# Moving the switch from the early to the late step sets ahead of the last row chunks, with finer per-step waits

A Trainium2 kernel in raw Bass, reviewed for correctness before it was run.

## The reference

~~~python
import numpy as np
import jax
import jax.numpy as jnp
def _softmax(x, axis=-1):
    return jax.nn.softmax(x, axis=axis)
def _gelu(x):
    return jax.nn.gelu(x, approximate=True)
def _silu(x):
    return jax.nn.silu(x)
def _sigmoid(x):
    return jax.nn.sigmoid(x)
def _layernorm(x, axis=-1, eps=1e-05):
    m = jnp.mean(x, axis=axis, keepdims=True)
    v = jnp.var(x, axis=axis, keepdims=True)
    return (x - m) / jnp.sqrt(v + eps)
def _scatter_add(tgt, idx, src, axis=0):
    return tgt.at[idx].add(src)
def _segment_sum(src, seg, n):
    return jax.ops.segment_sum(src, seg, n)
kernel_name = 'mk_gnn_resnorm_d2_gnn_r32_5aec2d'
def setup_inputs(seed: int=0):
    np.random.seed(seed)
    _w = jnp.asarray
    def _rec_inputs():
        import jax
        import jax.numpy as jnp
        _gk = jax.random.key(seed)
        x = -0.0005121 + 1.001 * jax.random.normal(jax.random.fold_in(_gk, 1), (50000, 64), jnp.float32)
        src = jax.random.randint(jax.random.fold_in(_gk, 2), (50000,), 0, 50000, jnp.int32)
        dst = jnp.minimum((50000 * jax.random.uniform(jax.random.fold_in(_gk, 3), (50000,)) ** 2.0).astype(jnp.int32), 49999)
        _o = jnp.argsort(dst, stable=True)
        src = src[_o]
        dst = dst[_o]
        edge_attr_64 = -9.77346e-05 + 0.999888 * jax.random.normal(jax.random.fold_in(_gk, 12), (50000, 64), jnp.float32)
        edge_weight = jax.random.uniform(jax.random.fold_in(_gk, 14), (50000,), jnp.float32, 0.0, 0.999999)
        return (x, src, dst, edge_attr_64, edge_weight)
    x, src, dst, edge_attr_64, edge_weight = _rec_inputs()
    def _L0_gnn_setup():
        import jax, jax.numpy as jnp
        import numpy as np
        N = 50000
        E = 25000
        D = 64
        key = jax.random.key(seed)
        k1, k2, k3, k4, k5, k6 = jax.random.split(key, 6)
        node_feats = jax.random.normal(k1, (N, D), dtype=jnp.float32)
        edge_feats = jax.random.normal(k2, (E, D), dtype=jnp.float32)
        src = jax.random.randint(k3, (E,), 0, N, dtype=jnp.int32)
        dst = jnp.sort(jax.random.randint(k4, (E,), 0, N, dtype=jnp.int32))
        lim = 1.0 / np.sqrt(D)
        W = jax.random.uniform(k5, (D, D), minval=-lim, maxval=lim, dtype=jnp.float32)
        b = jax.random.uniform(k6, (D,), minval=-lim, maxval=lim, dtype=jnp.float32)
        return {'node_feats': node_feats, 'edge_feats': edge_feats, 'src': src, 'dst': dst, 'W': W, 'b': b}
    _L0_gnn_all = _L0_gnn_setup()
    _L0_gnn_in = {k: v for k, v in _L0_gnn_all.items() if k in ('W', 'b')}
    del _L0_gnn_all
    def _L1_gnn_setup():
        import jax, jax.numpy as jnp
        import numpy as np
        N_NODES = 3125
        N_EDGES = 50000
        D_IN = 64
        D_OUT = 64
        key = jax.random.key(seed)
        k1, k2, k3, k4, k5 = jax.random.split(key, 5)
        x = jax.random.normal(k1, (N_NODES, D_IN), dtype=jnp.float32)
        edge_index = jax.random.randint(k2, (2, N_EDGES), 0, N_NODES, dtype=jnp.int64)
        edge_weight = jax.random.uniform(k3, (N_EDGES,), dtype=jnp.float32)
        W = jax.random.normal(k4, (D_OUT, D_IN), dtype=jnp.float32) / np.sqrt(D_IN)
        bias = jnp.zeros((D_OUT,), dtype=jnp.float32)
        prelu_w = jnp.array(0.25, dtype=jnp.float32)
        return {'x': x, 'edge_index': edge_index, 'edge_weight': edge_weight, 'W': W, 'bias': bias, 'prelu_w': prelu_w}
    _L1_gnn_all = _L1_gnn_setup()
    _L1_gnn_in = {k: v for k, v in _L1_gnn_all.items() if k in ('W', 'bias', 'prelu_w')}
    del _L1_gnn_all
    return {'x': x, 'src': src, 'dst': dst, 'edge_attr_64': edge_attr_64, 'edge_weight': edge_weight, 'L0_gnn_W': _L0_gnn_in['W'], 'L0_gnn_b': _L0_gnn_in['b'], 'L1_gnn_W': _L1_gnn_in['W'], 'L1_gnn_bias': _L1_gnn_in['bias'], 'L1_gnn_prelu_w': _L1_gnn_in['prelu_w']}
def reference(x, src, dst, edge_attr_64, edge_weight, L0_gnn_W, L0_gnn_b, L1_gnn_W, L1_gnn_bias, L1_gnn_prelu_w):
    import jax
    import jax.numpy as jnp
    def _L0_gnn_ref(node_feats, edge_feats, src, dst, W, b):
        import jax, jax.numpy as jnp
        import numpy as np
        N = 50000
        E = 25000
        D = 64
        m = node_feats[src] + edge_feats
        seg_max = jax.ops.segment_max(m, dst, num_segments=N)
        seg_max = jnp.where(jnp.isfinite(seg_max), seg_max, 0.0)
        ex = jnp.exp(m - seg_max[dst])
        denom = jax.ops.segment_sum(ex, dst, num_segments=N)
        a = ex / jnp.maximum(denom[dst], 1e-38)
        agg = jax.ops.segment_sum(m * a, dst, num_segments=N)
        out = jax.nn.relu(agg @ W.T + b) + node_feats
        return out
    def _L1_gnn_ref(x, edge_index, edge_weight, W, bias, prelu_w):
        import jax, jax.numpy as jnp
        import numpy as np
        N_NODES = 3125
        N_EDGES = 50000
        D_IN = 64
        D_OUT = 64
        N = x.shape[0]
        loop = jnp.arange(N, dtype=edge_index.dtype)
        src = jnp.concatenate([edge_index[0], loop])
        dst = jnp.concatenate([edge_index[1], loop])
        ew = jnp.concatenate([edge_weight, jnp.ones((N,), dtype=edge_weight.dtype)])
        deg = jax.ops.segment_sum(ew, dst, num_segments=N)
        dinv = jnp.where(deg > 0, jax.lax.rsqrt(jnp.maximum(deg, 1e-12)), 0.0)
        norm = dinv[src] * ew * dinv[dst]
        h = x @ W.T
        msg = h[src] * norm[:, None]
        out = jax.ops.segment_sum(msg, dst, num_segments=N) + bias
        return jnp.where(out > 0, out, prelu_w * out)
    edge_index = jnp.stack([src, dst])
    x = _layernorm(x + _L0_gnn_ref(x, edge_attr_64, src, dst, L0_gnn_W, L0_gnn_b), axis=-1)
    x = _layernorm(x + _L1_gnn_ref(x, edge_index, edge_weight, L1_gnn_W, L1_gnn_bias, L1_gnn_prelu_w), axis=-1)
    return x
_drawn_inputs = setup_inputs
def setup_inputs(seed=0):
    import zlib
    import numpy as np
    out = dict(_drawn_inputs(seed))
    spreads = {'L1_gnn_bias': (0.0, 0.1)}
    factors = {}
    for name, (base, spread) in spreads.items():
        noise = np.random.default_rng([zlib.crc32(name.encode()), seed]).standard_normal(out[name].shape)
        drawn = base * np.exp(spread * noise) if base else spread * noise
        out[name] = jnp.asarray(drawn.astype(out[name].dtype))
    for name, factor in factors.items():
        out[name] = (out[name] * factor).astype(out[name].dtype)
    return out
~~~

## The kernel before

This version passed the check below.

Parts that the change does not touch are left out, as marked.

~~~python
import concourse.bass as bass
from concourse import mybir
import numpy as np
from contextlib import ExitStack
F32 = mybir.dt.float32
BF16 = mybir.dt.bfloat16
I32 = mybir.dt.int32
ALU = mybir.AluOpType
ACT = mybir.ActivationFunctionType
AX_X = mybir.AxisListType.X
N = 50000
E = 50000
D = 64
P = 128
BLK = 256
Q = 4
WIN = Q * P
NB = -(-E // BLK)
NW = -(-N // WIN)
HALF_BLOCKS = NB // 2
HALF = HALF_BLOCKS * BLK
COLS = 2 * BLK
CHUNKS = HALF_BLOCKS // 2
SETS = 2 * (-(-(NB + NW) // 8))
EARLY = CHUNKS + 1
STEPS = 4 * SETS
R = D + 1
PAD_NODE = NW * WIN - 1
TAIL_E = E - (NB - 1) * BLK
TAIL_N = N - (NW - 1) * WIN
NODES = NW * Q
BATCH = NODES // CHUNKS
WB = BATCH // Q
BIG = 1.0e38
EPS = 1e-5
def constants():
    p = np.arange(P)
    ident = np.eye(P)
    node_of = np.zeros((P, Q, P))
    node_of[:] = (Q * p[None, :] + np.arange(Q)[:, None])[None] - WIN // 2
    shift = np.zeros((P, P))
    shift[p[:64], p[:64] + 64] = 1.0
    kept = np.concatenate([ident, shift], 1)
    i = np.arange(HALF_BLOCKS)
    order = np.stack([4 * (i // 2) + i % 2, 4 * (i // 2) + 2 + i % 2])
    setup = np.zeros((P, STEPS + 4 * HALF_BLOCKS + 2 * NB + 2 + WIN))
    setup[:, :STEPS] = np.arange(STEPS)
    at = STEPS
    for h_from in range(2):
        for h_to in range(2):
            before = order[h_from][:, None] < order[h_to][None, :]
            setup[:HALF_BLOCKS, at:at + HALF_BLOCKS] = before
            at += HALF_BLOCKS
    for h in range(2):
        setup[i, at + order[h]] = 1.0
        at += NB
    for h in range(2):
        setup[:HALF_BLOCKS, at + h] = order[h]
    setup[:, at + 2:] = node_of.reshape(P, -1)
    return kept.astype(np.float32), setup.astype(np.float32)
def gnn_kernel(nc, x, src, dst, ef, ew, w0t, b0, w1t, b1, slope, kept_d, setup_d, out, rows_d, x1_d, hs_d):
    ctx = ExitStack()
    with ctx:
        def sb(name, shape, dt=F32):
            return ctx.enter_context(nc.sbuf_tensor(name, shape, dt))
        def sem(name):
            return ctx.enter_context(nc.semaphore(name))
# ... lines 68 to 99 left out
        WORK = 14420
# ... lines 101 to 108 left out
        HB = HALF_BLOCKS
# ... lines 110 to 177 left out
        bank = [ctx.enter_context(nc.psum_tensor(f"bank{i}", [P, 512], F32)) for i in range(8)]
# ... lines 179 to 185 left out
        S = {n: sem("s_" + n) for n in names}
        ph = [{n: sem(f"s_{n}_{p}") for n in "rows_ready hi mid_in mid parts_ready built mm moved added".split()} for p in (1, 3)]
        for p, k in zip(ph, (1, 3)):
            p["stored"] = [sem(f"s_rows_stored{u}_{k}") for u in range(2)]
            p["steprow"] = [sem(f"s_steprow{u}_{k}") for u in range(8)]
        s_gath = [sem(f"s_gath{u}") for u in range(4)]
# ... lines 192 to 198 left out
        s_outst = [sem(f"s_out_stored{u}") for u in range(4)]
        def held(eng):
            eng.sem_inc(S["passed"], 1)
        def first(c, ring=2):
            return isinstance(c, int) and c < ring
        def uses(u, ring=2):
            return -(-(CHUNKS - u) // ring)
        def staged(eng, *stages):
            stages = [(*st, CHUNKS)[:4] for st in stages]
            deep = max(lag for lag, _, _, _ in stages)
            head = (deep + 7) // 4
            def turn(c, r, i):
                for lag, f, ring, n in stages:
                    if not isinstance(c, int) or 0 <= c - lag < n:
                        u = (r - lag) % ring
                        f(c - lag, u, (4 // ring) * i + (r - lag - u) // ring)
            for c in range(4 * head):
                turn(c, c % 4, c // 4)
            with eng.Fori(head, CHUNKS // 4) as i:
                for r in range(4):
                    turn(4 * i + r if r else 4 * i, r, i)
            for c in range(CHUNKS // 4 * 4, max(lag + n for lag, _, _, n in stages)):
                turn(c, c % 4, c // 4)
        def at(ap, i, n=1):
            return ap[:, bass.ds(i, n)]
        def uslot(n, v, alone):
            return bank[4 * v + n if alone else 4 + n][:, 0:Q * R].rearrange("p (q r) -> p q r", q=Q)
        def add(eng, instr, p, k, ready, sums):
            eng.wait_ge(p[ready], k + 1 - (4 * EARLY if ready == "moved" else 0))
            w = eng.value_load(at(wtab[0:1, :], k), min_val=0, max_val=NW - 1)
            cols = R if p is ph[0] else D
            a = acc[:, bass.ds(w, 1), :, 0:cols].rearrange("p w q r -> p (w q) r")
            if not (isinstance(k, int) and k == 0):
                eng.wait_ge(p["added"], k)
            instr.tensor_tensor(a, a, sums[:, :, 0:cols], ALU.add).then_inc(p["added"], 1)
        def load_step(eng, p, k, n, v):
            if isinstance(k, int) and k == STEPS - 1:
                j = NB
            else:
                held(eng)
                j = eng.value_load(at(jtab[0:1, :], k), min_val=0, max_val=NB - 1)
            eng.dma_start(steprow[:, 4 * v + n, :, :, :].rearrange("p t s r -> p (t s r)"),
                          rows_d[bass.ds(j * P, P), :]).then_inc(p["steprow"][4 * v + n], 16)
        def load_set(eng, p):
            def f(s, v, i):
                if not (isinstance(s, int) and s >= CHUNKS):
                    eng.wait_ge(p["stored"][v], 16 * (i + 1))
                    held(eng)
                for n in range(4):
                    if not first(s):
                        eng.wait_ge(p["mm"], 4 * s + n - 7)
                    load_step(eng, p, 4 * s + n, n, v)
            return f
        def blocks_of(v, h, lo=0):
            base = h * HALF + lo
            full = HB if base + HB * BLK <= E else HB - 1
            main = v[base:base + full * BLK].rearrange("(i j) -> i j", j=BLK)
            rest = v[base + full * BLK:min(E, base + HB * BLK)] if full < HB else None
            return full, main, rest
        def win_view(a, b):
            return a[bass.ds(b * WB * WIN, WB * WIN), :].rearrange("(w p q) f -> p w (q f)", p=P, q=Q)
        def own_view(a, b):
            return a.rearrange("(p n) f -> p n f", p=P)[:, bass.ds(BATCH * b, BATCH), :]
        LAST = (CHUNKS - 1) * WB * WIN
        def full_windows(a):
            return a[LAST:LAST + (WB - 1) * WIN, :].rearrange("(w p q) f -> p w (q f)", p=P, q=Q)
        def short_window(a):
            return a[LAST + (WB - 1) * WIN:N, :].rearrange("(p q) f -> p (q f)", q=Q)
        block = ctx.enter_context(nc.Block())
        @block.sync
        def _(sp):
            sp.dma_start(kept[:, :], kept_d).then_inc(S["consts_d"], 16)
            sp.dma_start(setc, setup_d).then_inc(S["consts_d"], 16)
            sp.wait_ge(S["pads"], 1)
            for nm, v, lo, s in (("srci", src, 0, "nat_s"), ("dsti", dst, 0, "nat_d"), ("nxti", dst, 1, "nat_d"),
                                 ("ew", ew, 0, "nat_w")):
                for h in range(2):
                    full, main, rest = blocks_of(v, h, lo)
                    sp.dma_start(nat[nm][0:full, h * BLK:(h + 1) * BLK], main).then_inc(S[s], 16)
                    if rest is not None:
                        n = rest.shape[0]
                        sp.dma_start(nat[nm][full:full + 1, h * BLK:h * BLK + n],
                                     rest.rearrange("(a n) -> a n", a=1)).then_inc(S[s], 16)
            rows97 = 2 * CHUNKS - 1
            r = E - rows97 * COLS
            sp.dma_start(curi[0:rows97, :], dst[0:rows97 * COLS].rearrange("(a n) -> a n", n=COLS)).then_inc(S["flags_d"], 16)
            sp.dma_start(curi[rows97:rows97 + 1, 0:r],
                         dst[rows97 * COLS:E].rearrange("(a n) -> a n", a=1)).then_inc(S["flags_d"], 16)
            sp.dma_start(prei[0:1, 1:COLS], dst[0:COLS - 1].rearrange("(a n) -> a n", a=1)).then_inc(S["flags_d"], 16)
            sp.dma_start(prei[1:rows97, :],
                         dst[COLS - 1:rows97 * COLS - 1].rearrange("(a n) -> a n", n=COLS)).then_inc(S["flags_d"], 16)
            sp.dma_start(prei[rows97:rows97 + 1, 0:r],
                         dst[rows97 * COLS - 1:E - 1].rearrange("(a n) -> a n", a=1)).then_inc(S["flags_d"], 16)
            sp.dma_start(fpi[1:HB, 0:1], dst[BLK - 1:BLK - 1 + (HB - 1) * BLK].rearrange("(a n) -> a n", n=BLK)[:, 0:1], allow_slow_non_contiguous=True).then_inc(S["misc_d"], 16)
            sp.dma_start(fpi[0:HB, 1:2], dst.rearrange("(a n) -> a n", n=1)[HALF - 1:HALF + (HB - 1) * BLK:BLK, :], allow_slow_non_contiguous=True).then_inc(S["misc_d"], 16)
            sp.dma_start(n0i, dst[HALF - 1:HALF].rearrange("(a n) -> a n", a=1).broadcast_to([P, 1])).then_inc(S["misc_d"], 16)
            for t, d in ((w0, w0t), (w1, w1t)):
                for h in range(2):
                    sp.dma_start(t[h * D:(h + 1) * D, h * D:(h + 1) * D], d).then_inc(S["weights_d"], 16)
            sp.dma_start(b0r[:, 0:D], b0.rearrange("(a n) -> a n", a=1).broadcast_to([P, D])).then_inc(S["weights_d"], 16)
            sp.dma_start(b1r[:, :], b1.rearrange("(a n) -> a n", a=1).broadcast_to([P, D])).then_inc(S["weights_d"], 16)
            sp.dma_start(slo[:, :], slope.broadcast_to([P, 1])).then_inc(S["weights_d"], 16)
            def load_idx(c, u, table):
                sp.dma_start(idx_now[u][:, :], at(table[:, :], 8 * c, 8)).then_inc(s_idx[u], 16)
            def load_ef(c, u, i):
                if not first(c, 4):
                    sp.wait_ge(S["tr"], c - 3)
                for h in range(2):
                    d = g1[u].rearrange("p (n h f) -> p n h f", n=4, h=2)[:, :, h, :]
                    if isinstance(c, int) and c == CHUNKS - 1 and h == 1:
                        r0 = (NB - 2) * BLK
                        sp.dma_start(d[:, 0:2, :], ef[r0:r0 + BLK, :].rearrange("(n p) f -> p n f", p=P)).then_inc(s_ef[u], 16)
                        sp.dma_start(d[0:TAIL_E, 2:3, :].rearrange("p t f -> p (t f)"), ef[r0 + BLK:E, :]).then_inc(s_ef[u], 16)
                    else:
                        sp.dma_start(d, ef[bass.ds(c * COLS + h * HALF, COLS), :].rearrange("(n p) f -> p n f", p=P)).then_inc(s_ef[u], 16)
                if isinstance(c, int) and c == 0:
                    sp.wait_ge(S["sources"], 1)
                load_idx(c, u, idx)
            def store_rows(p, tiles):
                def f(c, u, i):
                    sp.wait_ge(p["parts_ready"], c + 1)
                    dview = rows_d[bass.ds(c * 4 * P, 4 * P), :].rearrange("(j p) f -> p j f", p=P)
                    sp.dma_start(dview, tiles[u].rearrange("p (j f) -> p j f", j=4)).then_inc(p["stored"][u], 16)
                return f
            def late_sets(p):
                with sp.Fori(EARLY // 2, SETS // 2) as i:
                    for v in range(2):
                        for n in (0, 2):
                            sp.wait_ge(p["mm"], 8 * i + 4 * v + n - 7)
                            load_step(sp, p, 8 * i + 4 * v + n, n, v)
            def wait_tables(c, u, i):
                if isinstance(c, int) and c == 0:
                    sp.wait_ge(S["tables"], 1)
            staged(sp, (7, store_rows(ph[0], parts_w), 2), (0, load_ef, 4), (8, wait_tables, 2), (8, load_set(sp, ph[0]), 2, EARLY))
            sp.wait_ge(S["fix_row"], 1)
            sp.dma_start(rows_d[NB * P:(NB + 1) * P, :], fixrow[:, :, :, :].rearrange("p t s r -> p (t s r)")).then_inc(S["fix_store"], 16)
            late_sets(ph[0])
            def load_x(b, u, i):
                if not first(b, 4):
                    sp.wait_ge(S["z"], b - 3)
                tv = xin[u].rearrange("p (w f) -> p w f", w=WB)
                if isinstance(b, int) and b == CHUNKS - 1:
                    sp.dma_start(tv[:, 0:WB - 1, :], full_windows(x)).then_inc(s_xin[u], 16)
                    sp.dma_start(tv[0:TAIL_N // Q, WB - 1, :], short_window(x)).then_inc(s_xin[u], 16)
                else:
                    sp.dma_start(tv, win_view(x, b)).then_inc(s_xin[u], 16)
            def store_x1(b, u, i):
                sp.wait_ge(S["x1m"], b + 1)
                sp.dma_start(own_view(x1_d, b), x1s[u].rearrange("p (n f) -> p n f", f=D)).then_inc(s_x1st[u], 16)
            def store_h(b, u, i):
                sp.wait_ge(S["hs_out"], b + 1)
                sp.dma_start(own_view(hs_d, b), hst[u].rearrange("p (n f) -> p n f", f=D)).then_inc(s_hsst[u], 16)
            sp.wait_ge(ph[0]["added"], STEPS)
            staged(sp, (8, store_x1, 4), (11, store_h, 2), (0, load_x, 4))
            def next_idx(c, u, i):
                if not first(c, 4):
                    sp.wait_ge(ph[1]["hi"], c - 3)
                load_idx(c, u, idx_h)
            staged(sp, (5, store_rows(ph[1], parts3_w), 2), (0, next_idx, 4), (6, load_set(sp, ph[1]), 2, EARLY))
            late_sets(ph[1])
            for u in range(4):
                sp.wait_ge(s_x1st[u], 16 * uses(u, 4))
            sp.wait_ge(ph[1]["added"], 4 * EARLY)
            def load_x1(b, u, i):
                if not first(b, 4):
                    sp.wait_ge(S["o_x"], b - 3)
                sp.dma_start(xin[u].rearrange("p (n f) -> p n f", f=D), own_view(x1_d, b)).then_inc(s_x1in[u], 16)
            def store_out(b, u, i):
                sp.wait_ge(S["o_out"], b + 1)
                tv = x1s[u].rearrange("p (w f) -> p w f", w=WB)
                if isinstance(b, int) and b == CHUNKS - 1:
                    sp.dma_start(full_windows(out), tv[:, 0:WB - 1, :]).then_inc(s_outst[u], 16)
                    sp.dma_start(short_window(out), tv[0:TAIL_N // Q, WB - 1, :]).then_inc(s_outst[u], 16)
# ... lines 372 to 374 left out
            for u in range(4):
                sp.wait_ge(s_outst[u], 16 * (uses(u, 4) + (1 if u == (CHUNKS - 1) % 4 else 0)))
        @block.gpsimd
        def _(pool):
            def gather1(c, u, i):
                pool.wait_ge(s_idx[u], 16 * (i + 1))
                pool.wait_ge(s_ef[u], 32 * (i + 1) + (16 if isinstance(c, int) and c == CHUNKS - 1 else 0))
                held(pool)
                for h in range(2):
                    for b in range(2):
# ... lines 385 to 391 left out
            def late_adds(p):
                with pool.Fori(EARLY // 2, SETS // 2) as i:
                    for v in range(2):
                        for n in range(4):
# ... lines 396 to 411 left out
            for u in range(2):
                pool.wait_ge(s_hsst[u], 16 * uses(u))
            def gather3(c, u, i):
                pool.wait_ge(s_idx[u], 16 * (uses(u, 4) + i + 1))
                held(pool)
                for n in range(8):
                    nc.gpsimd.indirect_dma_start(g3[u][:, n * D:(n + 1) * D], None, hs_d[:, :],
# ... lines 419 to 435 left out
        def _(act):
# ... lines 437 to 458 left out
                act.wait_ge(S["relu_ready"], c + 1)
                nc.scalar.activation(dec[u], dec[u], ACT.Exp, scale=-1.0)
                nc.scalar.activation(ex[u], ex[u], ACT.Exp, scale=-1.0).then_inc(S["exp_ready"], 1)
            def high_part(p, r, t, u, c):
                act.wait_ge(p["rows_ready"], c + 1)
                nc.scalar.activation(t[u][:, :, 0, :], r[u][:, :, :], ACT.Copy).then_inc(p["hi"], 1)
            def middle_part(p, r, t):
                def f(c, u, i):
                    act.wait_ge(p["mid_in"], c + 1)
                    nc.scalar.activation(t[u][:, :, 1, :], r[u][:, :, :], ACT.Copy).then_inc(p["mid"], 1)
                return f
            def mask_rows(c, u, i):
                act.wait_ge(S["w_ready"], c + 1)
                if not first(c):
                    act.wait_ge(ph[0]["stored"][u], 16 * i)
                held(act)
                for h in range(2):
                    for b in range(2):
                        for t in range(2):
                            o = ((2 * b + t) * 2 + h) * D
                            nc.scalar.activation(rows[u][:, (2 * h + b) * 2 + t, 0:D], q_p[:, o:o + D], ACT.Copy,
                                                 scale=at(emit[:, t, h, :], 2 * c + b))
                    last = nc.scalar.activation(rows[u].rearrange("p (h b t) r -> p h b t r", h=2, b=2)[:, h, :, :, D],
                                                ewe[:, :, h, bass.ds(2 * c, 2)].rearrange("p t b -> p b t"), ACT.Copy)
                last.then_inc(ph[0]["rows_ready"], 1)
                high_part(ph[0], rows, parts, u, c)
            def capture(c, u, i):
                act.wait_ge(S["sum_ready"], c + 1)
                held(act)
                col = act.value_load(at(captab[0:1, :], c), min_val=0, max_val=COLS - 1)
                nc.scalar.activation(cap[:, bass.ds(c, 1), :].rearrange("p c a -> p a c"), msa[u][:, :, bass.ds(1 + col, 1)], ACT.Copy).then_inc(S["captured"], 1)
            staged(act, (2, recip, 2), (1, exps, 2), (4, middle_part(ph[0], rows, parts), 2), (0, copy_m, 2), (3, mask_rows, 2), (1, capture, 2))
            act.wait_ge(S["fix_q"], 1)
            nc.scalar.activation(fixs[:, 9:11], fixs[:, 7:9], ACT.Exp).then_inc(S["fix_a"], 1)
            def late_moves(p):
                act.wait_ge(p["added"], 4 * EARLY)
                cols = R if p is ph[0] else D
                for v in range(2):
                    for n in (1, 3):
                        load_step(act, p, 4 * (EARLY + v) + n, n, v)
                def two_sets(i, last):
                    for v in range(2):
                        for n in range(4):
                            k = 8 * i + 4 * v + n
                            act.wait_ge(p["mm"], k + 1)
                            act.wait_ge(p["added"], k - 7)
                            nc.scalar.activation(moved[:, 4 * v + n, :, 0:cols], uslot(n, v, True)[:, :, 0:cols], ACT.Copy).then_inc(p["moved"], 1)
                            if n % 2 and not last:
                                load_step(act, p, k + 8, n, v)
                with act.Fori(EARLY // 2, SETS // 2 - 2) as i:
                    two_sets(i, False)
                act.wait_ge(S["fix_store"], 16)
                two_sets(SETS // 2 - 2, False)
                two_sets(SETS // 2 - 1, True)
            late_moves(ph[0])
            nc.scalar.preload_act_table_set("sqrt_and_others")
            act.wait_ge(S["deg_max"], 1)
            nc.scalar.activation(dinv[:, :], dinv[:, :], ACT.Sqrt).then_inc(S["dinv_sqrt"], 1)
            def square(cen, sum2, done):
                def f(b, u, i):
                    act.wait_ge(S[cen], b + 1)
                    if not first(b):
                        act.wait_ge(S[sum2], b - 1)
                    held(act)
                    nc.scalar.activation(sq[u].rearrange("p (n f) -> p n f", f=D), accn[:, bass.ds(8 * b, 8), 0:D], ACT.Square).then_inc(S[done], 1)
                return f
            def deviation(var_ready, done):
                def f(b, u, i):
                    act.wait_ge(S[var_ready], b + 1)
                    held(act)
                    nc.scalar.activation(at(rstd, 8 * b, 8), at(var, 8 * b, 8), ACT.Sqrt).then_inc(S[done], 1)
                return f
            def evac2(b, u, i):
# ... lines 532 to 535 left out
            def scale_h(b, u, i):
                act.wait_ge(S["hsp"], b + 1)
                if not first(b):
                    act.wait_ge(s_hsst[u], 16 * i)
                    act.wait_ge(S["hs_acc"], b - 1)
                held(act)
                for n in range(BATCH):
                    last = nc.scalar.activation(hst[u][:, n * D:(n + 1) * D], h_p[u][:, n * D:(n + 1) * D], ACT.Copy,
# ... lines 544 to 546 left out
            def weight_rows(c, u, i):
                act.wait_ge(s_g3[u], 128 * (i + 1))
                v, before = u % 2, 2 * i + u // 2
                if not first(c):
                    act.wait_ge(ph[1]["stored"][v], 16 * before)
                held(act)
                for h in range(2):
                    for b in range(2):
                        for t in range(2):
                            n = (2 * h + b) * 2 + t
                            last = nc.scalar.activation(rows3[v][:, n, 0:D], g3[u][:, n * D:(n + 1) * D], ACT.Copy,
                                                        scale=at(ewe[:, t, h, :], 2 * c + b))
                last.then_inc(ph[1]["rows_ready"], 1)
                high_part(ph[1], rows3, parts3, v, c)
            act.wait_ge(S["p3_clear"], 1)
            staged(act, (2, middle_part(ph[1], rows3, parts3), 2), (1, weight_rows, 4))
            late_moves(ph[1])
            act.wait_ge(ph[1]["added"], STEPS)
            held(act)
            def scale_sum(b, u, i):
                for n in range(BATCH):
# ... lines 568 to 572 left out
        def _(dve):
# ... lines 574 to 578 left out
            V = nc.vector
# ... lines 580 to 649 left out
            link(V.tensor_single_scalar(sci[:, 0:1], sci[:, 0:1], 9, ALU.arith_shift_right))
            V.tensor_copy(sc[:, 4:5], sci[:, 0:1])
            V.tensor_scalar(sc[:, 2:3], sc[:, 0:1], 1.0, None, ALU.is_ge)
            link(V.tensor_scalar(sc[:, 3:4], sc[:, 0:1], -1.0, 0.0, ALU.add, ALU.max))
            link(V.tensor_scalar(sc[:, 6:7], sc[:, 4:5], -float(WIN), 1.0, ALU.mult, ALU.add))
            link(V.tensor_tensor(sc[:, 5:6], sc[:, 6:7], sc[:, 1:2], ALU.add))
            link(V.tensor_tensor(sc[:, 5:6], sc[:, 5:6], sc[:, 2:3], ALU.mult))
            link(V.tensor_scalar(capf, kf[0:1, 0:CHUNKS + 1], -float(COLS), sc[:, 3:4], ALU.mult, ALU.add))
            link(V.tensor_scalar(capf, capf, 0.0, float(COLS - 1), ALU.max, ALU.min))
            V.tensor_copy(captab[:, :], capf)
            link(V.tensor_copy(sci[:, 1:2], sc[:, 3:4]))
            link(V.tensor_single_scalar(sci[:, 1:2], sci[:, 1:2], 9, ALU.arith_shift_right))
            V.tensor_copy(captab[:, CHUNKS:CHUNKS + 1], sci[:, 1:2])
            dve.wait_ge(S["ppe2"], 1)
            for t in range(2):
                V.scalar_tensor_tensor(rel[:, t, :], kf, -float(WIN), bank[t][:, 0:STEPS], ALU.mult, ALU.add)
            V.tensor_tensor(rowf, bank[4][0:1, 0:STEPS], kf[0:1, :], ALU.add)
            V.tensor_copy(rowj, bank[5][0:1, 0:STEPS])
            link(V.tensor_scalar(sc[:, 7:8], sc[:, 5:6], -1.0 - WIN // 2, None, ALU.add))
            V.tensor_copy(rel[0:1, 0, STEPS - 1:], sc[:, 7:8])
            V.tensor_copy(rowf[:, STEPS - 1:], sc[:, 4:5])
            link(V.memset(rowj[:, STEPS - 1:], float(NB - 1)))
            link(V.tensor_scalar(rowf, rowf, float(NW - 1), None, ALU.min))
            V.tensor_copy(wtab[:, :], rowf)
            V.tensor_copy(jtab[:, :], rowj)
            V.tensor_single_scalar(quad, idx[:, :], 2, ALU.arith_shift_right)
            V.tensor_single_scalar(win, idx[:, :], 9, ALU.arith_shift_right)
            link(V.tensor_copy(idxf, idx[:, :]))
            V.tensor_copy(quad_f, quad)
            link(V.tensor_copy(win_f, win))
            link(V.scalar_tensor_tensor(idxf, quad_f, float(NODES - Q), idxf, ALU.mult, ALU.add))
            link(V.scalar_tensor_tensor(idxf, win_f, float(Q - P * NODES), idxf, ALU.mult, ALU.add))
            link(V.tensor_copy(idx_h[:, :], idxf))
            V.memset(sc[:, 15:16], 0.0).then_inc(S["tables"], 1)
            def build(p, n):
                def f(s, v, i):
                    if n == 0 and not (isinstance(s, int) and s == 0):
                        dve.wait_ge(p["mm"], 4 * s)
                    for t in range(2):
                        last = V.tensor_scalar(onehot[:, n, t, :], node_of16[:, :], at(rel[:, t, :], 4 * s + n), None, ALU.is_equal)
                    last.then_inc(p["built"], 1)
                return f
            def add_step(p, n):
                def f(s, v, i):
                    if p is ph[0] and n == 0 and isinstance(s, int) and s == 0:
                        dve.wait_ge(S["acc_init"], 1)
                    add(dve, V, p, 4 * s + n, "mm", uslot(n, v, False))
                return f
            def steps_of(p, lag):
                return [st for n in range(4) for st in ((lag + 1, add_step(p, n), 2, EARLY), (lag, build(p, n), 2, EARLY))]
            def late_sets(p):
                with dve.Fori(EARLY, SETS) as s:
                    for n in range(4):
                        dve.wait_ge(p["mm"], 4 * s + n - 3)
                        for t in range(2):
                            last = V.tensor_scalar(onehot[:, n, t, :], node_of16[:, :], at(rel[:, t, :], 4 * s + n), None, ALU.is_equal)
                        last.then_inc(p["built"], 1)
            def after_high(p, r, t):
                def f(c, u, i):
                    dve.wait_ge(p["hi"], c + 1)
                    V.tensor_tensor(r[u][:, :, :], r[u][:, :, :], t[u][:, :, 0, :], ALU.subtract).then_inc(p["mid_in"], 1)
                return f
            def low_part(p, r, t):
                def f(c, u, i):
                    dve.wait_ge(p["mid"], c + 1)
                    V.tensor_tensor(t[u][:, :, 2, :], r[u][:, :, :], t[u][:, :, 1, :], ALU.subtract).then_inc(p["parts_ready"], 1)
                return f
            def scan_max(c, u, i):
                dve.wait_ge(S["m_ready"], c + 1)
                if not (isinstance(c, int) and c == 0):
                    dve.wait_ge(S["max_ready"], c)
                if not first(c):
                    dve.wait_ge(S["z_ready"], c - 1)
                    dve.wait_ge(S["captured"], c - 1)
# ... lines 724 to 726 left out
            def scan_sums(c, u, i):
                dve.wait_ge(S["exp_ready"], c + 1)
                if not first(c):
                    dve.wait_ge(S["rc_ready"], c - 1)
                if not (isinstance(c, int) and c == 0):
                    dve.wait_ge(S["sum_ready"], c)
                V.tensor_tensor_scan(run_den[u][:, 1:], dec[u], ex[u], run_den[1 - u][:, COLS:], ALU.mult, ALU.add).then_inc(S["den_ready"], 1)
# ... lines 734 to 767 left out
            late_sets(ph[0])
            dve.wait_ge(ph[0]["added"], STEPS)
            V.tensor_scalar(dinv[:, :], accn[:, :, D], 1.0e-12, None, ALU.max).then_inc(S["deg_max"], 1)
            V.tensor_scalar(rdin, accn[:, :, D], 0.0, None, ALU.is_gt)
# ... lines 772 to 778 left out
            def relu_x(b, u, i):
                dve.wait_ge(s_xin[u], 16 * (i + 1) + (16 if isinstance(b, int) and b == CHUNKS - 1 else 0))
                V.scalar_tensor_tensor(nodes(b), nodes(b), 0.0, xin[u].rearrange("p (n f) -> p n f", f=D), ALU.max, ALU.add).then_inc(S["z1"], 1)
            def centre(ready, summed, done):
# ... lines 783 to 810 left out
            for u in range(2):
                dve.wait_ge(s_hsst[u], 16 * uses(u))
            staged(dve, *steps_of(ph[1], 5), (2, low_part(ph[1], rows3, parts3), 2),
                   (1, after_high(ph[1], rows3, parts3), 2))
            late_sets(ph[1])
            dve.wait_ge(ph[1]["added"], STEPS)
            def negatives(b, u, i):
                dve.wait_ge(S["o_b"], b + 1)
# ... lines 819 to 826 left out
        @block.tensor
        def _(pe):
            T = nc.tensor
            pe.wait_ge(S["src_ready"], 1)
            for bk, nm in ((2, "src"), (0, "dst"), (1, "nxt"), (3, "ew")):
                if nm == "dst":
                    last.then_inc(S["ppe0"], 1)
                    pe.wait_ge(S["cst16"], 1)
                for t in range(2):
                    for h in range(2):
                        o = (t * 2 + h) * HB
                        last = T.matmul(bank[bk][:, o:o + HB], nat[nm][:, h * BLK + t * P:h * BLK + (t + 1) * P], ident[0:HB, 0:HB],
                                 start=True, stop=True)
            for h in range(2):
                for hf in range(2):
                    T.matmul(bank[4][0:HB, h:h + 1], before[:, hf, h, :], cnt[:, hf:hf + 1], start=(hf == 0), stop=(hf == 1))
            T.matmul(bank[5][0:1, 0:1], crs, one, start=True, stop=True).then_inc(S["ppe1"], 1)
            pe.wait_ge(S["cst16"], 2)
            for t in range(2):
                for h in range(2):
                    T.matmul(bank[t][:, 0:STEPS], dadj[:, h * BLK + t * P:h * BLK + (t + 1) * P], oh[:, h, :], start=(h == 0), stop=(h == 1))
            for h in range(2):
                T.matmul(bank[4][0:1, 0:STEPS], fms[:, h:h + 1], oh[:, h, :], start=(h == 0), stop=(h == 1))
            for h in range(2):
                last = T.matmul(bank[5][0:1, 0:STEPS], order[:, h:h + 1], oh[:, h, :], start=(h == 0), stop=(h == 1))
            last.then_inc(S["ppe2"], 1)
            def steps(p, s, v, i, alone):
                for n in range(4):
                    k = 4 * s + n
                    pe.wait_ge(p["steprow"][4 * v + n], 16 * (i + 1))
                    pe.wait_ge(p["built"], k + 1)
                    if alone and not (isinstance(s, int) and s < EARLY + 2):
                        pe.wait_ge(p["moved"], k - 7 - 4 * EARLY)
                    elif alone:
                        pe.wait_ge(p["added"], 4 * EARLY)
                    elif not (isinstance(s, int) and s == 0):
                        pe.wait_ge(p["added"], 4 * s)
                    u = uslot(n, v, alone)
                    cols = R if p is ph[0] else D
                    for q in range(Q):
                        for t in range(2):
                            for part in range(3):
                                last = T.matmul(u[:, q, 0:cols], onehot[:, n, t, q * P:(q + 1) * P], steprow[:, 4 * v + n, t, part, 0:cols],
                                                start=(t == 0 and part == 0), stop=(t == 1 and part == 2))
                    last.then_inc(p["mm"], 1)
            def early_sets(p):
                return lambda s, v, i: steps(p, s, v, i, False)
            def late_sets(p):
                pe.wait_ge(p["added"], 4 * EARLY)
                for v in range(2):
                    steps(p, EARLY + v, v, EARLY // 2, True)
                with pe.Fori(EARLY // 2 + 1, SETS // 2) as i:
                    steps(p, 2 * i, 0, i, True)
                    steps(p, 2 * i + 1, 1, i, True)
            def transposes(c, u4, i):
                pe.wait_ge(s_gath[u4], 128 * (i + 1))
                u = u4 % 2
                if not first(c):
                    pe.wait_ge(S["exp_ready"], c - 1)
                if not first(c, 1):
                    pe.wait_ge(S["max_ready"], c)
                sel = spread[:, bass.ds(c, 1), :].rearrange("k c m -> k (c m)")
                T.matmul(n_p[:, :], sel, starts[0:2 * CHUNKS, :], start=True, stop=True)
                for n in range(4):
                    last = T.matmul(m_p[u][:, n * P:(n + 1) * P], g1[u4][:, n * P:(n + 1) * P], ident, start=(n == 0), stop=(n == 3),
                                    is_transpose=True, skip_group_check=True)
                last.then_inc(S["tr"], 1)
            def against_max(c, u, i):
                pe.wait_ge(S["max_ready"], c + 1)
                sel = spread[:, bass.ds(c, 1), :].rearrange("k c m -> k (c m)")
                T.matmul(m_p[u][:, :], sel, minus_starts[0:2 * CHUNKS, :], start=False, stop=False, skip_group_check=True)
                T.matmul(m_p[u][:, :], nident[:, :], run_max[u][:, 0:COLS], start=False, stop=True, skip_group_check=True).then_inc(S["z_ready"], 1)
            def product(c, u, i):
                pe.wait_ge(S["q_ready"], c + 1)
                if not first(c, 1):
                    pe.wait_ge(ph[0]["rows_ready"], c)
                for b in range(2):
                    for t in range(2):
                        o = (2 * b + t) * P
                        last = T.matmul(q_p[:, o:o + P], q1[u][:, o:o + P], w0[:, :], start=True, stop=True)
                last.then_inc(S["w_ready"], 1)
            pe.wait_ge(S["sources"], 1)
            pe.wait_ge(S["tables"], 1)
            pe.wait_ge(S["weights_d"], 16 * 7)
            staged(pe, (1, against_max, 2), (0, transposes, 4), (3, product, 2), (7, early_sets(ph[0]), 2, EARLY))
            pe.wait_ge(ph[0]["added"], 4 * EARLY)
            pe.wait_ge(S["sum_ready"], CHUNKS)
            T.matmul(bank[7][:, 400:403], shift, msa[0][:, :, COLS], start=True, stop=True).then_inc(S["fix_pe"], 1)
# ... lines 915 to 917 left out
            late_sets(ph[0])
            pe.wait_ge(ph[0]["added"], STEPS)
            def transpose2(b, u4, i):
                pe.wait_ge(S["x1m"], b + 1)
# ... lines 922 to 934 left out
            pe.wait_ge(S["hs_acc"], CHUNKS)
            staged(pe, (5, early_sets(ph[1]), 2, EARLY))
            late_sets(ph[1])
def kernel(x, src, dst, edge_attr_64, edge_weight, L0_gnn_W, L0_gnn_b, L1_gnn_W, L1_gnn_bias, L1_gnn_prelu_w):
# ... lines 939 to 949 left out
    args = [nc.dram_tensor("in_" + n, a.shape, mybir.dt.from_np(a.dtype), kind="ExternalInput").ap() for n, a in arrays.items()]
    args.append(nc.dram_tensor("out_0", (N, D), F32, kind="ExternalOutput").ap())
    for n, shape in (("rows", ((NB + 1) * P, 2 * 3 * R)), ("x1", (P * NODES, D)), ("hs", (P * NODES, D))):
        args.append(nc.dram_tensor(n + "_dram", shape, BF16 if n == "rows" else F32, kind="Internal").ap())
# ... lines 954 to 957 left out
~~~

## The change

The segment-sum steps run first as early sets, interleaved with row production on half of the PSUM banks, and then as late sets on all eight banks with ScalarE moving the sums and GpSimd adding them. The change cuts `EARLY` from `CHUNKS + 1` to `CHUNKS - 7`, so more sets take the faster late path. The early waits become per step: one-hot rebuilds wait on `4 * s + n - 3` and TensorE waits on `added` at `k - 3`. `all_stored` and a `rows_ready` wait guard the late path, because it now begins from sets whose chunks used to be covered by the early path.

~~~diff
--- before.py
+++ after.py
@@ -21,9 +21,9 @@
 HALF = HALF_BLOCKS * BLK
 COLS = 2 * BLK
 CHUNKS = HALF_BLOCKS // 2
 SETS = 2 * (-(-(NB + NW) // 8))
-EARLY = CHUNKS + 1
+EARLY = CHUNKS - 7
 STEPS = 4 * SETS
 R = D + 1
 PAD_NODE = NW * WIN - 1
 TAIL_E = E - (NB - 1) * BLK
@@ -240,16 +240,18 @@
             eng.dma_start(steprow[:, 4 * v + n, :, :, :].rearrange("p t s r -> p (t s r)"),
                           rows_d[bass.ds(j * P, P), :]).then_inc(p["steprow"][4 * v + n], 16)
         def load_set(eng, p):
             def f(s, v, i):
-                if not (isinstance(s, int) and s >= CHUNKS):
-                    eng.wait_ge(p["stored"][v], 16 * (i + 1))
-                    held(eng)
+                eng.wait_ge(p["stored"][v], 16 * (i + 1))
+                held(eng)
                 for n in range(4):
                     if not first(s):
                         eng.wait_ge(p["mm"], 4 * s + n - 7)
                     load_step(eng, p, 4 * s + n, n, v)
             return f
+        def all_stored(eng, p):
+            for u in range(2):
+                eng.wait_ge(p["stored"][u], 16 * uses(u))
         def blocks_of(v, h, lo=0):
             base = h * HALF + lo
             full = HB if base + HB * BLK <= E else HB - 1
             main = v[base:base + full * BLK].rearrange("(i j) -> i j", j=BLK)
@@ -320,8 +322,9 @@
                     dview = rows_d[bass.ds(c * 4 * P, 4 * P), :].rearrange("(j p) f -> p j f", p=P)
                     sp.dma_start(dview, tiles[u].rearrange("p (j f) -> p j f", j=4)).then_inc(p["stored"][u], 16)
                 return f
             def late_sets(p):
+                all_stored(sp, p)
                 with sp.Fori(EARLY // 2, SETS // 2) as i:
                     for v in range(2):
                         for n in (0, 2):
                             sp.wait_ge(p["mm"], 8 * i + 4 * v + n - 7)
@@ -491,8 +494,9 @@
             act.wait_ge(S["fix_q"], 1)
             nc.scalar.activation(fixs[:, 9:11], fixs[:, 7:9], ACT.Exp).then_inc(S["fix_a"], 1)
             def late_moves(p):
                 act.wait_ge(p["added"], 4 * EARLY)
+                all_stored(act, p)
                 cols = R if p is ph[0] else D
                 for v in range(2):
                     for n in (1, 3):
                         load_step(act, p, 4 * (EARLY + v) + n, n, v)
@@ -682,10 +686,10 @@
             link(V.tensor_copy(idx_h[:, :], idxf))
             V.memset(sc[:, 15:16], 0.0).then_inc(S["tables"], 1)
             def build(p, n):
                 def f(s, v, i):
-                    if n == 0 and not (isinstance(s, int) and s == 0):
-                        dve.wait_ge(p["mm"], 4 * s)
+                    if not (isinstance(s, int) and s == 0):
+                        dve.wait_ge(p["mm"], 4 * s + n - 3)
                     for t in range(2):
                         last = V.tensor_scalar(onehot[:, n, t, :], node_of16[:, :], at(rel[:, t, :], 4 * s + n), None, ALU.is_equal)
                     last.then_inc(p["built"], 1)
                 return f
@@ -859,9 +863,9 @@
                         pe.wait_ge(p["moved"], k - 7 - 4 * EARLY)
                     elif alone:
                         pe.wait_ge(p["added"], 4 * EARLY)
                     elif not (isinstance(s, int) and s == 0):
-                        pe.wait_ge(p["added"], 4 * s)
+                        pe.wait_ge(p["added"], k - 3)
                     u = uslot(n, v, alone)
                     cols = R if p is ph[0] else D
                     for q in range(Q):
                         for t in range(2):
@@ -872,8 +876,9 @@
             def early_sets(p):
                 return lambda s, v, i: steps(p, s, v, i, False)
             def late_sets(p):
                 pe.wait_ge(p["added"], 4 * EARLY)
+                pe.wait_ge(p["rows_ready"], CHUNKS)
                 for v in range(2):
                     steps(p, EARLY + v, v, EARLY // 2, True)
                 with pe.Fori(EARLY // 2 + 1, SETS // 2) as i:
                     steps(p, 2 * i, 0, i, True)
~~~

## The check

The check is the build for the chip, then a run in the instruction-level simulator with its race detector on. The run must end, and the outputs must be finite and agree with the reference within bounds. The ways it can end:

A. it passes
B. a data race: two accesses to the same memory (SBUF, PSUM or DRAM) that nothing orders, a PSUM bank conflict among them
C. a semaphore race: a wait that different increments can meet, or an increment or clear that is not ordered with a wait and can change what the wait sees
D. deadlock or hang: instructions wait on each other for ever, whether the build finds the cycle, the simulator stops, or the run times out
E. NaN or inf turns up in an output or on the way
F. wrong values: finite, but they differ from the reference by more than the check allows
G. a read of memory that was never written or still holds another tile's data, or an access out of bounds
H. the build refuses the kernel: no space, an operand or instruction that the hardware rules do not allow, or a check of the builder such as low-precision accumulation
I. the chip stops the program with an error

## The review, before the run

Constants: NB = 196, NW = 98, CHUNKS = 49, SETS = 74, STEPS = 296. `EARLY` goes from 50 to 42. It stays even, so `EARLY // 2` = 21 is exact.

**Checked and found safe**
- `all_stored`: `uses(0)` = 25 and `uses(1)` = 24, which match 49 stores over two slots.
- Early one-hot reuse: `4 * s + n - 3` means step 4(s-1)+n has finished, which is the last reader of `onehot[:, n]`.
- Early PSUM reuse: bank `4 + n` was last used by step k-4, and `added >= k - 3` covers its add. DVE issues add(s-1, n) before build(s, n), so no cycle appears.
- First late loads: ScalarE waits for `added` 168. SP waits for `mm` 161 and up. Both free the right `steprow` slot.
- Banks 0 to 3 in phase 0: `rows_ready >= CHUNKS` covers `q_p`, and `sum_ready` covers the earlier chain.
- Last step: k = 295 is still a Python integer in `two_sets(SETS // 2 - 2, False)`, after the `fix_store` wait.
- The moved and added offsets use `4 * EARLY` consistently.

**Stage bounds in `staged` (least trusted)**
The limit n is tested only for integer turns: `if not isinstance(c, int) or 0 <= c - lag < n`. Inside `Fori(head, CHUNKS // 4)` every stage runs unconditionally, with c up to 4·11+3 = 47. A stage limited to `EARLY` is therefore correct only if 47 - lag < EARLY. With 50 this always held. With 42 it needs lag >= 6.

- Phase 0: SP uses lag 8 and TensorE lag 7, so both are fine. The DVE lag is in omitted lines and is presumably similar.
- Phase 1: SP `load_set` uses lag 6, so its last looped set is 41. The DVE add uses lag 6 and also ends at 41.
- Phase 1: DVE build comes from `steps_of(ph[1], 5)`, and TensorE runs `(5, early_sets(ph[1]), 2, EARLY)`. At c = 47 both run set 42, which belongs to the late path.

**Consequences in phase 1**
- The extra build raises `built` to 172. The extra TensorE set waits for `steprow` 16·22, which the late loaders of SP and ScalarE supply. Its `added` wait of 165 to 168 is also met, so it does not hang. It writes banks 4 to 7 and raises `mm` to 172, but no add consumes it.
- Both late loops then start again at set 42, with `mm` and `built` four too high throughout.
- `onehot`: DVE's late build of (42, 0) waits only for `mm >= 165`, already met. It rewrites `onehot[:, 0]` while nothing orders it against the extra step 168, released by the first build. Build (43, 0) waits for `mm >= 169`, which the extra step satisfies. It can overwrite the buffer before late step 168 reads it.
- PSUM: ScalarE's first move waits for `mm >= 169`, met by the extra step that wrote bank 4. It then reads `uslot(0, 0, True)`, bank 0. TensorE's late step 168 writes bank 0 after waiting only for `added` and already-met counts. The read and the write are unordered. The Trainium skill's PSUM page says two engines in one bank and quadrant at once is a collision.
- `steprow`: SP loads (44, 0) after `mm >= 169`, while the late repeat of step 168 still has to read slot 0.

Every late wait on `mm` or `built` for a count above 168 can pass one set early, so no later wait repairs this. Totals end at 300 against waits of at most 296, so the run would finish. Without a detector the sums would be wrong. With the race detector on, the unordered accesses are reported first. `mm` and `built` each have one incrementing engine in program order, so the fault is in the memory accesses. Indices stay in range (171 < 296), and bank 0 already holds data from earlier phases.

Chances: A 6%, B 81%, C 3%, D 4%, E 1%, F 3%, G 1%, H 1%, I 0%.

Forecast: B

## The result

The version failed with a data race.

~~~text
RaceCondition: Single-core race (core 0)
READ(onehot) without proper synchronization with prior op WRITE(onehot) which is DVE instruction #2222, but this READ is only synchronized with DVE instructions through #2221.
Prior Instruction I-11298 : DVE TensorScalarPtr out=[dt.bfloat16@onehot_set:[[4096, 128], [1, 512]]] in=[dt.bfloat16@node_of16_set:[[512, 128], [1, 512]], dt.float32@rel_set:R[DVE_tmp_11301][[592, 128], [1, 1]]] op0=AluOpType.is_equal reverse0=False op1=AluOpType.bypass reverse1=False apply_transpose=False is_tensor_scalar_addr=False is_scalar_tensor_tensor=False is_tensor_tensor_scan=False negate_second_output=False 
Current Instruction I-15183 :  PE Matmult wait:S[s_added_3]>=R[PE_tmp_15180] out=[dt.float32@bank4_set:[[512, 128], [1, 64]]] in=[dt.bfloat16@steprow_set:[[3120, 128], [1, 64]], dt.bfloat16@onehot_set:[[4096, 128], [1, 128]]] start_tensor_calc=True stop_tensor_calc=False tile_size=(128, 128) tile_position=(0, 0) 
~~~

## The repair

A later version passed the same check. Against the failing version:

~~~diff
--- before.py
+++ after.py
@@ -16,19 +16,19 @@
 Q = 4
 WIN = Q * P
 NB = -(-E // BLK)
 NW = -(-N // WIN)
 HALF_BLOCKS = NB // 2
 HALF = HALF_BLOCKS * BLK
 COLS = 2 * BLK
 CHUNKS = HALF_BLOCKS // 2
 SETS = 2 * (-(-(NB + NW) // 8))
-EARLY = CHUNKS - 7
+EARLY = CHUNKS - 5
 STEPS = 4 * SETS
 R = D + 1
 PAD_NODE = NW * WIN - 1
 TAIL_E = E - (NB - 1) * BLK
 TAIL_N = N - (NW - 1) * WIN
 NODES = NW * Q
 BATCH = NODES // CHUNKS
 WB = BATCH // Q
 BIG = 1.0e38
@@ -200,18 +200,19 @@
         def held(eng):
             eng.sem_inc(S["passed"], 1)
         def first(c, ring=2):
             return isinstance(c, int) and c < ring
         def uses(u, ring=2):
             return -(-(CHUNKS - u) // ring)
         def staged(eng, *stages):
             stages = [(*st, CHUNKS)[:4] for st in stages]
             deep = max(lag for lag, _, _, _ in stages)
+            assert all(lag + n >= CHUNKS // 4 * 4 for lag, _, _, n in stages)
             head = (deep + 7) // 4
             def turn(c, r, i):
                 for lag, f, ring, n in stages:
                     if not isinstance(c, int) or 0 <= c - lag < n:
                         u = (r - lag) % ring
                         f(c - lag, u, (4 // ring) * i + (r - lag - u) // ring)
             for c in range(4 * head):
                 turn(c, c % 4, c // 4)
             with eng.Fori(head, CHUNKS // 4) as i:
~~~

## Which parts matter

Each of these was run through the same check:

- only the part of the repair at lines 25 to 25 (from `EARLY = CHUNKS - 7`) of the failing version: passed the check
- only the part of the repair at lines 209 to 209 (from `head = (deep + 7) // 4`) of the failing version: was refused by the build ("AssertionError:  /   line 960, in kernel: gnn_kernel(nc, *args) /   line 577, in gnn_kernel: @block.vector")

## Why

**The fault.** `staged` tests a stage's limit only when the turn number is a Python integer: `if not isinstance(c, int) or 0 <= c - lag < n:`. Inside `with eng.Fori(head, CHUNKS // 4) as i:` the turn number is a loop value, so every stage runs on every trip. CHUNKS is 49, so the last looped turn is 4·11 + 3 = 47. A stage with lag L therefore runs at least up to item 47 - L, whatever its limit.

The limits were safe while `EARLY` was 50. With 42, a stage limited to `EARLY` needs a lag of at least 6. In phase 1 the DVE adds and SP's `load_set` have lag 6 and stop at set 41. The DVE builds come from `steps_of(ph[1], 5)` and TensorE runs `(5, early_sets(ph[1]), 2, EARLY)`. Both run set 42 at turn 47. Set 42 is also the first set of the late path, so it is built and multiplied twice.

**How the message arises.**
- The reader is TensorE on `bank4_set`, with a register-valued wait on `s_added_3`. On TensorE only the early path in phase 1 makes that wait from a loop value, through `pe.wait_ge(p["added"], k - 3)`. Late steps wait on `moved` or on the constant `4 * EARLY`. The read is the first matmul of extra step 168 (set 42, n = 0).
- That step waits for `steprow` slot 0, which SP's late loop loads after `all_stored(sp, p)`. The last of the 49 stores follows `parts_ready` 49, which comes from the last `low_part` on DVE. That is DVE's last instruction before its late loop, and it fits #2221.
- The next DVE instruction is the late loop's first rebuild of `onehot[:, 0, 0, :]`. It fits #2222. Its wait, `dve.wait_ge(p["mm"], 4 * s + n - 3)`, asks for 165, which says nothing about step 168. The extra step's `built` wait of 169 is met by the earlier staged build. Nothing orders the pair.

From there `mm` and `built` run four ahead, so every late wait on them for a count above 168 can pass one set early.

**The repair.** `EARLY = CHUNKS - 5` gives 44. The smallest limited lag in the printed stages is 5, and 47 - 5 = 42 is below 44. For the stages at lag 5, set 42 still runs in the looped turn 47 but is now an early set, and the sets after it fall in integer turns where the limit is tested, so each set runs once. 44 is also even, as `EARLY // 2` requires. This line alone passed the check, so it cures the fault.

The line `assert all(lag + n >= CHUNKS // 4 * 4 for lag, _, _, n in stages)` repairs nothing. Alone it made the build refuse the kernel in the vector block, since 5 + 42 = 47 is below 48. With 44 it holds and serves as a guard.

**Not settled.** The tool gives no source lines, so tying #2221 and #2222 to `low_part` and the late rebuild is an inference. The DVE lag of phase 0 is in omitted lines. The assertion names only the vector block, so it does not say which call there failed. No run shows the values that the failing version would have produced.

## On a chip

The fault itself can do harm on a chip, though the reported pair alone rewrites `onehot[:, 0]` with the same step's values. With `mm` four too high, by the code the build of set 43 can overwrite `onehot` before late step 168 reads it, and ScalarE can move bank 0 while TensorE writes it, which the Trainium skill's PSUM page describes as a bank collision with wrong data and an error status. This rests on the code and that page; no chip run is shown.

## The review in hindsight

The review was right in letter and cause. The deciding step was to read the guard `if not isinstance(c, int) or 0 <= c - lag < n` and see that it does not act inside `Fori`, then to compute the last looped turn: "47 - lag < EARLY. With 50 this always held. With 42 it needs lag >= 6." It then checked each printed lag and found the two stages at lag 5.

The first memory conflict it lists is the pair the tool reported: the late build of (42, 0) "rewrites `onehot[:, 0]` while nothing orders it against the extra step 168".

One small gap remains. It did not note that this rewrite stores the same one-hot values, so that pair alone would not spoil a sum. The harm comes from the later accesses it listed, where the counts are a set ahead.

It left the phase 0 DVE lag as "presumably similar", because those lines are left out. The reported semaphore belongs to phase 1, so the forecast did not depend on it.

## What to carry to other kernels

When a constant that bounds a software-pipelined stage is lowered, check that the bound is still enforced where the loop counter is a run-time value, not only in the unrolled head and tail. Compute the last item each stage reaches in the loop, last turn minus lag, for every stage with its own limit. One extra trip that raises shared counters lets later waits on those counters pass early. An assertion at build time in the scheduling helper catches this, as the run with only the assertion showed.
